# A change to a kernel

A Trainium2 kernel in raw Bass. Each change is traced through the code before it is run; then its result is given, and at the end why.

## The inputs

The reference program's inputs, by name, type and shape:

~~~text
L0_attn_x: float32 [8, 512, 256]
L0_attn_log_A_real: float32 [256, 64]
L0_attn_A_imag: float32 [256, 64]
L0_attn_C_re: float32 [256, 64]
L0_attn_C_im: float32 [256, 64]
L0_attn_log_dt: float32 [256]
L0_attn_D: float32 [256]
L0_attn_ln_w: float32 [256]
L0_attn_ln_b: float32 [256]
L0_ffn_ln_g: float32 [256]
L0_ffn_ln_b: float32 [256]
L0_ffn_rW: float32 [256, 8]
L0_ffn_rb: float32 [8]
L0_ffn_W1: float32 [8, 256, 512]
L0_ffn_b1: float32 [8, 512]
L0_ffn_W2: float32 [8, 512, 256]
L0_ffn_b2: float32 [8, 256]
~~~

## The kernel

This version passes the check below. Parts that the changes do not touch are left out, as marked.

~~~python
import concourse.bass as bass
from concourse import mybir
from concourse.alu_op_type import AluOpType as ALU
F32 = mybir.dt.float32
F32R = mybir.dt.float32r
BF16 = mybir.dt.bfloat16
I32 = mybir.dt.int32
U32 = mybir.dt.uint32
ACT = mybir.ActivationFunctionType
AX = mybir.AxisListType
P = 128
B, T, H, N = 8, 512, 256, 64
E, F = 8, 512
EPS = 1e-5
KT = T // P
QN, PN = 32, 16
QH, PH = QN // 2, PN // 2
GROUP = 4
REGION = B * T + P
LAG = 3
TILES = 2 * B * T // P + E - 1
ROWS = E * REGION
ROUND = 12582912.0
TURN = 6.283185
W = H + 2
TRASH = 2 * B * T
UNROLL = 6
KB = 1024
BASE = 16512
class Seq:
    def __init__(self, eng, sem):
        self.eng, self.sem, self.n = eng, sem, 0
    def inc(self, ins):
        ins.then_inc(self.sem, 1)
        self.n += 1
    def wait(self):
        self.eng.wait_ge(self.sem, self.n)
TAB = E * E + 2 * (TILES + 1)
def program(nc, x, fwd_tab, inv_tab, lag_tab, swap_in, phase_in, ident_in, upper_in, tile_tab, lar, aim, cre, cim,
            ldt, d_skip, ln_w, ln_b, ffn_g, ffn_b, r_w, r_b, w1, b1, w2, b2, out, dbg=None):
    sems = {}
    def sem(name):
        if name not in sems:
            sems[name] = nc.alloc_semaphore(name)
        return sems[name]
    def at(name, shape, dt, off):
        return nc.alloc_sbuf_tensor_at(name, shape, dt, offset=BASE + off)
    o0 = 128 * KB + 64
    vq = at("vq", [P, H, QN], F32, 0)
    tq = at("tq", [P, QH, H], F32, o0 + 12 * KB)
    vp = at("vp", [P, PN, H], F32, 32 * KB)
    mag_p = at("mag_p", [P, PN, H], F32, 48 * KB)
    mag_q = at("mag_q", [P, QN, H], F32, 96 * KB)
    xs = [at(f"xs{b}", [P, 4, H], F32, k * KB) for b, k in enumerate((80, 84, 88, 92, 96, 100, 112, 116))]
    kf = at("kf", [P, 2, KT, H], F32, 104 * KB)
    zn = [at(f"zn{i}", [P, 4, W], F32, 120 * KB + 4 * i * 4 * W) for i in range(2)]
    zn += [at(f"zn{i}", [P, 4, W], F32, o0 + 4 * (i - 2) * 4 * W) for i in (2, 3)]
    xn = at("xn", [P, 4, H], F32, o0)
    pm = [at(f"pm{i}", [P, 2, 2, H], F32, o0 + (4 + 4 * i) * KB) for i in range(2)]
    ft = at("ft", [P, 2, 2, T], F32, o0 + 12 * KB)
    it = at("it", [P, 2, KT, 2 * P], F32, o0 + 20 * KB)
    yf = [at(f"yf{i}", [P, 2, KT, H], F32, o0 + (28 + 8 * i) * KB) for i in range(2)]
    lag = at("lag", [P, KT, 2 * KT, P], F32, 64 * KB)
    tmp = [at(f"tmp{i}", [P, 2, 2, H], F32, o0 + (44 + 4 * i) * KB) for i in range(2)]
    s_sb = at("s_sb", [P, 2, H], F32, o0 + 52 * KB)
    r = at("r", [P, 4, H], F32, o0 + 54 * KB)
    o = at("o", [P, 4, H], F32, o0 + 58 * KB)
    dl = at("dl", [P, 4, H], F32, o0 + 62 * KB)
    zt = at("zt", [P, 2, T], F32, o0 + 66 * KB)
    lwb = at("lwb", [P, 2, H], F32, o0 + 70 * KB)
    turn_p = at("turn_p", [P, PH, H], F32, o0 + 28 * KB)
    turn_q = at("turn_q", [P, QH, H], F32, o0 + 36 * KB)
    by_re = at("by_re", [P, PH, H], F32, o0 + 36 * KB)
    by_im = at("by_im", [P, PH, H], F32, o0 + 44 * KB)
    k_t = at("k_t", [P, KT, H], F32, o0 + 58 * KB)
    qt = at("qt", [P, 2, H], F32, o0 + 59 * KB)
    raw = at("raw", [P, 4, 2, N], F32, o0 + 62 * KB)
    ang = at("ang", [P, 4, 2, N], F32, o0 + 64 * KB)
# ... lines 79 to 84 left out
    upper_f = at("upper_f", [P, 2, P], F32, o0 + 61 * KB)
    phase = at("phase", [P, 2], F32, c0 + 1024)
    rnd = at("rnd", [P, 1], F32, c0 + 1056)
    dtv = at("dtv", [P, 2, 2], F32, c0 + 1536)
# ... lines 89 to 114 left out
    d_rep = at("d_rep", [P, H], F32, o0 + 72 * KB)
# ... lines 116 to 149 left out
    psum = nc.alloc_psum_tensor("psum", [P, 8 * 512], F32)
    def bank(n, w=1):
        return psum[:, 512 * n:512 * (n + w)]
    fw = [[bank(2 * i + c).rearrange("p (k h) -> p k h", k=2) for c in range(2)] for i in range(2)]
    iv = [bank(4 + c) for c in range(2)]
    tp = [bank(6), bank(7)]
    tp_last = {B - 2: [bank(2), bank(3)], B - 1: [bank(0), bank(1)]}
    ps_z = [bank(7 * i)[:, 0:256].rearrange("p (k t) -> p k t", k=2) for i in range(2)]
    ps_h = [bank(1 + i) for i in range(2)]
    ps_t = [bank(3 + i).rearrange("p (k t) -> p k t", k=4) for i in range(2)]
    ps_y = [bank(5 + i)[:, 0:H] for i in range(2)]
    k_out = [bank(4 * (1 - ht), 4).rearrange("p (g c) -> p g c", g=P // GROUP) for ht in range(2)]
    def wide_bank(n):
        return bank(2 + n % 6).rearrange("p (s h) -> p s h", s=2)
    def k_block(ht, j, to):
        return (k_t[32 * to:32 * to + 32, :, ht * P:(ht + 1) * P].rearrange("p l (g j) -> p l g j", j=GROUP)[:, :, :, j],
                k_out[ht][32 * j:32 * j + 32, :, PN * j:PN * j + PN].rearrange("p g (l c) -> p l g c", c=4)[:, :, :, to])
    def w_at(e, c, at_, n):
        return ws[:, bass.ds(e, 1), c, at_:at_ + n].rearrange("p a n -> p (a n)")
    z_rows = nc.dram_tensor("z_rows", [ROWS, W], F32, kind="Internal").ap()
    y_rows = nc.dram_tensor("y_rows", [TRASH + P, H], F32, kind="Internal").ap()
    x1_dram = nc.dram_tensor("x1_dram", [P, B, 4, H], F32, kind="Internal").ap()
    def rep(a, parts=P):
        return bass.AP(a.tensor, a.offset, [[0, parts]] + [list(q) for q in a.ap])
    def hn(a):
        return a.rearrange("(t p) n -> p t n", p=P)
    def steps(step):
        for n in range(-1, B + LAG):
            step(n)
    def gate(eng):
        eng.sem_inc(sem(f"gate_{eng.engine.name}"), 1)
    class Row:
        def __init__(self, n, k):
            self.b, self.live, self.par = n + k, 0 <= n + k < B, (n + k) % 2
        def first(self, n=1):
            return self.b < n
    loaded = {}
    def tiles(eng, part):
        loaded[eng.engine.name] = {}
        for i in range(-2, 3):
            part(i, i % 2, i)
        with eng.Fori(0, (TILES - 5) // UNROLL) as j:
            loaded[eng.engine.name] = {}
            for u in range(UNROLL):
                part(j * UNROLL + (3 + u), (1 + u) % 2, u)
        loaded[eng.engine.name] = {}
        for i in range(TILES - 2, TILES + 1):
            part(i, i % 2, i)
    def load_expert(eng, e):
        eng.dma_start(w_raw[e][:, 0:1024].rearrange("p (k f) -> p k f", k=2),
                      w1[e].rearrange("(k p) f -> p k f", p=P)).then_inc(sem(f"in_w{e}"), 16)
        eng.dma_start(w_raw[e][:, 1024:2048].rearrange("p (k f) -> p k f", k=4),
                      w2[e].rearrange("(k p) f -> p k f", p=P)).then_inc(sem(f"in_w{e}"), 16)
    def back(n):
        return n * -1 + (B - 1)
    ps_mix = [bank(2 * i, 2) for i in range(2)]
    def route(b):
        return tp_last.get(b, tp)
    def buf(b):
        return b % 2 if b < 6 else b - 4
    def live(t):
        return not isinstance(t, int) or 0 <= t < TILES
    def expert(eng, t, u):
        if u not in loaded[eng.engine.name]:
            loaded[eng.engine.name][u] = eng.value_load(tab[0:1, 1, bass.ds(t, 1)], min_val=0, max_val=E - 1)
        return loaded[eng.engine.name][u]
    def early(t, n=1):
        return isinstance(t, int) and t < n
    with nc.Block() as block:
        @block.sync
        def _(sp):
# ... lines 221 to 224 left out
            sp.dma_start(ident[:, :], ident_in).then_inc(sem("in_modes"), 16)
            sp.dma_start(phase[:, :], phase_in).then_inc(sem("in_modes"), 16)
            sp.dma_start(raw[:, 2], hn(cre)).then_inc(sem("in_coef"), 16)
            sp.dma_start(raw[:, 3], hn(cim)).then_inc(sem("in_coef"), 16)
            sp.dma_start(swap[:, :, :], swap_in).then_inc(sem("in_swap"), 16)
            sp.dma_start(upper_f[:, :, :], upper_in).then_inc(sem("in_upper"), 16)
            sp.dma_start(d_rep[:, :], rep(d_skip)).then_inc(sem("in_small"), 16)
            sp.dma_start(lwb[:, 0, :], rep(ln_w)).then_inc(sem("in_small"), 16)
            sp.dma_start(lwb[:, 1, :], rep(ln_b)).then_inc(sem("in_small"), 16)
# ... lines 234 to 240 left out
            for b in (0, 1):
                sp.dma_start(xs[b][:, :, :], x[:, b]).then_inc(sem("in_x"), 16)
            sp.dma_start(lag[:, :, :, :], lag_tab).then_inc(sem("in_lag"), 16)
            for b in (2, 3):
                sp.dma_start(xs[b][:, :, :], x[:, b]).then_inc(sem("in_x2"), 16)
# ... lines 246 to 251 left out
            for e in range(5):
                if e == 4:
                    sp.wait_ge(sem("kf_mm"), 2)
                load_expert(sp, e)
            def store_x1(lo, hi):
                for b in range(lo, hi):
                    sp.wait_ge(sem("x1_ready"), b + 1)
                    sp.dma_start(x1_dram[:, b], xs[b][:, :, :]).then_inc(sem("x1_stored"), 16)
                sp.wait_ge(sem("x1_stored"), 16 * hi)
# ... lines 261 to 286 left out
            def load_z(t, par):
                row = sp.value_load(tab[0:1, 0, bass.ds(t, 1)], min_val=0, max_val=ROWS - P)
                if not (isinstance(t, int) and t < 2):
                    sp.wait_ge(sem("tz_mm"), t - 1)
                    sp.wait_ge(sem("dest_ready"), t - 1)
                sp.dma_start(z_in[par][:, :], z_rows[bass.ds(row, P), :]).then_inc(sem(f"z_in{par}"), 16)
# ... lines 293 to 320 left out
        def _(act):
            seq = Seq(act, sem("act_seq"))
            def sigma(row, slot):
                act.wait_ge(sem(f"var{slot}"), row.b + 1)
                if not row.first():
                    act.wait_ge(sem(USES[slot]), row.b)
                nc.scalar.activation(sd[:, slot, :], mv[slot][:, :, 1], ACT.Sqrt, bias=eps[:, slot // 3:slot // 3 + 1],
                                     scale=1.0 + EPS if slot == 3 else 1.0).then_inc(sem(f"sd{slot}"), 1)
            def normalise(new):
                act.wait_ge(sem("st_x"), new.b + 1)
                if not new.first():
                    act.wait_ge(sem("pm_ready"), 2 * new.b)
                for k in range(4):
                    last = nc.scalar.activation(xn[:, k], xs[new.b][:, k], ACT.Identity, bias=rs[:, 0, 4 + k:5 + k],
                                                scale=rs[:, 0, k:k + 1])
                last.then_inc(sem("xn_ready"), 1)
            act.wait_ge(sem("in_modes"), 80)
            nc.scalar.activation(dtv[:, 1, :], dtv[:, 0, :], ACT.Exp)
            nc.scalar.activation(raw[:, 0], raw[:, 0], ACT.Exp).then_inc(sem("k_exp"), 1)
            act.wait_ge(sem("k_ua"), 1)
            nc.scalar.activation(sm[:, 0], quant[:, 1, :, 0, :], ACT.Tanh, scale=0.5).then_inc(sem("k_tanh"), 1)
            act.wait_ge(sem("k_tr"), 1)
            nc.scalar.copy(qt[:, :, :], bank(0).rearrange("p (q h) -> p q h", q=2)).then_inc(sem("k_qt"), 1)
            act.wait_ge(sem("k_qt"), 1)
            act.wait_ge(sem("k_ang"), 1)
            nc.scalar.activation(ang[:, :, :, :], ang[:, :, :, :], ACT.Sin, scale=TURN).then_inc(sem("k_trig"), 1)
            for i in range(QH):
                last = nc.scalar.activation(tq[:, i], qt[:, 0], ACT.Identity, bias=phase[:, 0:1], scale=i + 0.5)
                if i % 8 == 7:
                    last.then_inc(sem("k_yq"), 1)
            act.wait_ge(sem("k_yp"), 1)
            act.wait_ge(sem("one"), 1)
            nc.scalar.activation(turn_p[:, :, :], vp[:, PH:PN], ACT.Identity, bias=rnd[:, 0:1]).then_inc(sem("k_kp"), 1)
            for u in range(2):
                act.wait_ge(sem("k_yq"), u + 1)
                nc.scalar.activation(turn_q[:, 8 * u:8 * u + 8], tq[:, 8 * u:8 * u + 8], ACT.Identity,
                                     bias=rnd[:, 0:1]).then_inc(sem("k_kq"), 1)
            act.wait_ge(sem("k_fp"), 1)
            nc.scalar.activation(turn_p[:, :, :], vp[:, PH:PN], ACT.Sin, scale=-TURN).then_inc(sem("k_sin_p"), 1)
            for u in range(2):
                act.wait_ge(sem("k_fq"), u + 1)
                qs = slice(8 * u, 8 * u + 8)
                nc.scalar.activation(tq[:, qs], tq[:, qs], ACT.Sin, scale=-TURN).then_inc(sem("k_sin_q"), 1)
            for i in range(PN):
                last = nc.scalar.activation(mag_p[:, i], qt[:, 1], ACT.Exp, scale=float(QN * coarse(i)))
            last.then_inc(sem("k_mag_p"), 1)
            for i in range(QN):
                last = nc.scalar.activation(mag_q[:, i], qt[:, 1], ACT.Exp, scale=float(fine(i)))
                if i % 8 == 7:
                    last.then_inc(sem("k_mag_q"), 1)
            act.wait_ge(sem("one"), 1)
            sigma(Row(-2, 2), 0)
            normalise(Row(-2, 2))
            sigma(Row(-1, 2), 0)
            normalise(Row(-1, 2))
            def renormalise(mid):
                sigma(mid, 3)
                act.wait_ge(sem("st_x1"), mid.b + 1)
                if 2 <= mid.b < 6:
                    act.wait_ge(sem(f"scattered{mid.par}"), 64 * (mid.b - mid.par))
                elif mid.b == 6:
                    act.wait_ge(sem("fwd_mm"), 2 * B)
                for k in range(4):
                    last = nc.scalar.activation(zn[buf(mid.b)][:, k, 0:H], xs[mid.b][:, k],
                                                ACT.Identity, bias=rs[:, 3, 4 + k:5 + k], scale=rs[:, 3, k:k + 1])
                last.then_inc(sem("zn_ready"), 1)
            def split_high(e):
                act.wait_ge(sem(f"in_w{e}"), 32)
                nc.scalar.copy(ws[:, e, 0], w_raw[e][:, :]).then_inc(sem("w_high"), 1)
            def step(n):
                new, inv, cur, mid, tail = (Row(n, k) for k in (2, 0, -1, -2, -LAG))
# ... lines 392 to 401 left out
                if tail.live:
# ... lines 403 to 405 left out
                    for k in range(2):
                        nc.scalar.activation(zt[:, k, :], route(tail.b)[k], ACT.Identity, bias=gb[:, 1, k:k + 1],
                                             scale=gb[:, 0, k:k + 1]).then_inc(sem("zt_ready"), 1)
                if new.live and new.b > 1:
                    normalise(new)
                if n == B:
                    renormalise(mid)
                if cur.live:
                    sigma(cur, 1)
                    act.wait_ge(sem("st_o"), cur.b + 1)
                    if not cur.first():
                        act.wait_ge(sem("x1_ready"), cur.b)
                    for k in range(4):
                        last = nc.scalar.activation(dl[:, k], o[:, k], ACT.Identity, bias=rs[:, 1, 4 + k:5 + k],
                                                    scale=rs[:, 1, k:k + 1])
                    last.then_inc(sem("dl_ready"), 1)
                if inv.live:
                    act.wait_ge(sem("inv_mm"), inv.b + 1)
                    if not inv.first():
                        act.wait_ge(sem("r_ready"), inv.b)
                    nc.scalar.copy(s_sb[:, :, :], iv[1].rearrange("p (j h) -> p j h", j=2)).then_inc(sem("s_copied"), 1)
                if mid.live and n != B:
                    renormalise(mid)
                for e in HIGH.get(n, ()):
                    split_high(e)
            for u in range(2):
                act.wait_ge(sem("kf_mm"), u + 1)
                nc.scalar.copy(kf[:, 1, 2 * u:2 * u + 2],
                               bank(6 + u).rearrange("p (k h) -> p k h", k=2)).then_inc(sem(f"kf_ready{u}"), 1)
            steps(step)
            act.wait_ge(sem("pad_set"), 1)
            nc.scalar.activation(rsm[:, 0], stat1[:, :, 1, :], ACT.Sqrt, bias=eps[:, 0:1]).then_inc(sem("rsm_sd"), 1)
            split_high(E - 1)
            act.wait_ge(sem("wsm_sub"), 1)
            nc.scalar.activation(wsm[:, :, :, :], wsm[:, :, :, :], ACT.Exp).then_inc(sem("wsm_exp"), 1)
            def part(i, par, u):
                t, q = i + 2, par
                if live(t):
                    act.wait_ge(sem("tz_mm"), t + 1)
                    if not early(t):
                        act.wait_ge(sem("z_split"), t)
                    for k in range(2):
                        last = nc.scalar.activation(z_f[:, k], ps_z[q][:, k], ACT.Identity, bias=gb[:, 1, k:k + 1],
                                                    scale=gb[:, 0, k:k + 1])
                    last.then_inc(sem("zf_ready"), 1)
                t, q = i, par
                if live(t):
                    act.wait_ge(sem("th_mm"), t + 1)
                    if not early(t, 2):
                        act.wait_ge(sem("l2_mm"), t - 1)
                    nc.scalar.copy(h_hl[q][:, 0], ps_t[q]).then_inc(sem("h_high"), 1)
                t, q = i + 1, 1 - par
                if live(t):
# ... lines 459 to 463 left out
            def base(n):
                b = back(n)
                for k in range(4):
                    last = nc.scalar.activation(acc[:, bass.ds(n, 1), k].rearrange("p a h -> p (a h)"),
                                                x1m[:, bass.ds(b, 1), k].rearrange("p a h -> p (a h)"), ACT.Identity,
                                                bias=rsm[:, 1, bass.ds(b, 1), k], scale=rsm[:, 0, bass.ds(b, 1), k])
                last.then_inc(sem("m_base"), 1)
            def close(b, par):
                act.wait_ge(sem("m_var"), b + 1)
                nc.scalar.activation(rm[:, par, 0, :], mvm[par][:, :, 1], ACT.Sqrt, bias=eps[:, 0:1]).then_inc(sem("m_sd"), 1)
                act.wait_ge(sem("m_rs"), b + 1)
                for k in range(4):
                    row = acc[:, bass.ds(b, 1), k].rearrange("p a h -> p (a h)")
                    last = nc.scalar.activation(row, row, ACT.Identity,
                                                bias=rm[:, par, 2, k:k + 1], scale=rm[:, par, 1, k:k + 1])
                last.then_inc(sem("m_fin"), 1)
# ... lines 480 to 498 left out
        def _(dve):
            seq = Seq(dve, sem("dve_seq"))
            V = nc.vector
            def do(ins, fill=iter(())):
                seq.inc(ins)
                for other in fill:
                    other()
                    break
                seq.wait()
            def stats(src, slot):
                for k in range(4):
                    last = V.bn_stats(st[:, slot, k, :], src(k))
                do(last)
                for k in range(4):
                    last = V.bn_aggr(mv[slot][:, k, :], st[:, slot, k, :])
                last.then_inc(sem(f"var{slot}"), 1)
# ... lines 515 to 523 left out
            def twice(a):
                return a.unsqueeze(1).to_broadcast([P, 2, N])
            def pair(a):
                return a.unsqueeze(1).to_broadcast([P, 2, 2, N])
            for ht in range(2):
                V.tensor_scalar(quant[:, 0, ht], twice(raw[:, 1, ht]), dtv[:, 1, ht:ht + 1], 0.15915494309189535,
                                ALU.mult, ALU.mult)
                last = V.tensor_scalar(quant[:, 1, ht], twice(raw[:, 0, ht]), dtv[:, 1, ht:ht + 1], -1.0,
                                       ALU.mult, ALU.mult)
            last.then_inc(sem("k_ua"), 1)
            dve.wait_ge(sem("k_ua"), 1)
            theta = quant[:, 0, :, 0]
            V.tensor_scalar(ang[:, 0], theta, 0.5, 0.25, ALU.mult, ALU.add)
            V.tensor_scalar(ang[:, 1], theta, 0.5, None, ALU.mult)
            V.tensor_scalar(ang[:, 2], theta, T / 2.0, 0.25, ALU.mult, ALU.add)
            do(V.tensor_scalar(ang[:, 3], theta, T / 2.0, None, ALU.mult))
            do(V.tensor_scalar(sm[:, 10:14], ang[:, :, :, :], ROUND, ROUND, ALU.add, ALU.subtract))
            V.tensor_tensor(ang[:, :, :, :], ang[:, :, :, :], sm[:, 10:14], ALU.subtract).then_inc(sem("k_ang"), 1)
            dve.wait_ge(sem("k_tanh"), 1)
            do(V.tensor_scalar(sm[:, 1], sm[:, 0], -1.0, 1.0, ALU.mult, ALU.add))
            do(V.reciprocal(sm[:, 1], sm[:, 1]))
            V.scalar_tensor_tensor(sm[:, 2], sm[:, 0], 2.0, sm[:, 1], ALU.mult, ALU.mult)
            seq.inc(V.tensor_scalar(sm[:, 3], sm[:, 1], 2.0, None, ALU.mult))
            dve.wait_ge(sem("k_qt"), 1)
            for j in range(PH):
                last = V.tensor_scalar(vp[:, PH + j], qt[:, 0], QN * (j + 0.5), phase[:, 0:1], ALU.mult, ALU.add)
            last.then_inc(sem("k_yp"), 1)
            dve.wait_ge(sem("in_coef"), 32)
            V.tensor_tensor(sm[:, 4:6], raw[:, 0:2], raw[:, 0:2], ALU.mult)
            V.tensor_tensor(sm[:, 6:8], raw[:, 2:4], pair(raw[:, 0]), ALU.mult)
            do(V.tensor_tensor(sm[:, 8:10], raw[:, 2:4], pair(raw[:, 1]), ALU.mult))
            V.tensor_tensor(sm[:, 10], sm[:, 4], sm[:, 5], ALU.add)
            V.tensor_tensor(sm[:, 12], sm[:, 6], sm[:, 9], ALU.subtract)
            do(V.tensor_tensor(sm[:, 13], sm[:, 8], sm[:, 7], ALU.add))
            do(V.reciprocal(sm[:, 10], sm[:, 10]))
            V.scalar_tensor_tensor(sm[:, 12:14], sm[:, 12:14], -2.0, pair(sm[:, 10]), ALU.mult, ALU.mult)
            dve.wait_ge(sem("k_trig"), 1)
            do(V.tensor_tensor(sm[:, 2:4], sm[:, 2:4], ang[:, 0:2], ALU.mult))
            V.tensor_tensor(sm[:, 4:6], sm[:, 2:4], pair(ang[:, 2]), ALU.mult)
            do(V.tensor_tensor(sm[:, 6:8], sm[:, 2:4], pair(ang[:, 3]), ALU.mult))
            V.tensor_tensor(sm[:, 8], sm[:, 4], sm[:, 7], ALU.subtract)
            do(V.tensor_tensor(sm[:, 9], sm[:, 6], sm[:, 5], ALU.add))
            V.tensor_tensor(sm[:, 2:4], sm[:, 8:10], pair(sm[:, 12]), ALU.mult)
            do(V.tensor_tensor(sm[:, 4:6], sm[:, 8:10], pair(sm[:, 13]), ALU.mult))
            def both(a):
                return a.unsqueeze(2).to_broadcast([P, 2, 2, N])
            V.tensor_tensor(quant[:, 2], both(sm[:, 2]), both(sm[:, 5]), ALU.subtract)
            V.tensor_tensor(quant[:, 3], both(sm[:, 4]), both(sm[:, 3]), ALU.add).then_inc(sem("k_quant"), 1)
            dve.wait_ge(sem("k_kp"), 1)
            V.scalar_tensor_tensor(vp[:, PH:PN], turn_p[:, :, :], ROUND, vp[:, PH:PN], ALU.subtract,
                                   ALU.subtract).then_inc(sem("k_fp"), 1)
            for u in range(2):
                dve.wait_ge(sem("k_kq"), u + 1)
                qs = slice(8 * u, 8 * u + 8)
                V.scalar_tensor_tensor(tq[:, qs], turn_q[:, qs], ROUND, tq[:, qs], ALU.subtract,
                                       ALU.subtract).then_inc(sem("k_fq"), 1)
            dve.wait_ge(sem("k_fq"), 2)
            dve.wait_ge(sem("k_sin_p"), 1)
            dve.wait_ge(sem("k_tr"), 2)
            for u in range(PH // 2):
                for c, into in enumerate((by_re, by_im)):
                    V.tensor_tensor(into[:, 2 * u:2 * u + 2], turn_p[:, 2 * u:2 * u + 2],
                                    bank(1)[:, c * H:(c + 1) * H].unsqueeze(1).to_broadcast([P, 2, H]),
                                    ALU.mult).then_inc(sem("k_by"), 1)
            dve.wait_ge(sem("k_mag_p"), 1)
            for n in range(PN // 2):
                dve.wait_ge(sem("k_w"), n + 1)
                at_ = 2 * (n // 2) + PH * (n % 2)
                V.tensor_tensor(vp[:, at_:at_ + 2], mag_p[:, at_:at_ + 2], wide_bank(n), ALU.mult).then_inc(sem("k_pf"), 1)
            dve.wait_ge(sem("k_sin_q"), 2)
            for u in range(4):
                dve.wait_ge(sem("k_mag_q"), u + 1)
                qs = slice(8 * u, 8 * u + 8)
                into = vq[:, :, qs].rearrange("p h q -> p q h")
                wave = tq[:, 8 * (u % 2):8 * (u % 2) + 8]
                if u < 2:
                    V.scalar_tensor_tensor(into, wave, phase[:, 1:2], mag_q[:, qs], ALU.mult,
                                           ALU.mult).then_inc(sem("k_qf"), 1)
                else:
                    V.tensor_tensor(into, wave, mag_q[:, qs], ALU.mult).then_inc(sem("k_qf"), 1)
            dve.wait_ge(sem("in_upper"), 16)
            V.tensor_copy(upper[:, :, :], upper_f[:, :, :]).then_inc(sem("upper_set"), 1)
            def mult(row, u):
                if row.first():
                    dve.wait_ge(sem("kf_mm"), u + 1)
                    for k in range(2):
                        last = V.tensor_tensor(kf[:, 0, 2 * u + k], bank(4 + u)[:, k * H:(k + 1) * H], d_rep[:, :], ALU.add)
                    last.then_inc(sem(f"kf_ready{u}"), 1)
                    dve.wait_ge(sem(f"kf_ready{u}"), 2)
                n, par = row.b * 2 + u, row.par
                dve.wait_ge(sem("fwd_mm"), n + 1)
                if not row.first():
                    dve.wait_ge(sem("yf_ready"), 2 * n - 2)
                if not row.first(2):
                    dve.wait_ge(sem("inv_mm"), row.b - 1)
                re, im = fw[u]
                ks = slice(2 * u, 2 * u + 2)
                V.tensor_tensor(yf[par][:, 0, ks], re, kf[:, 0, ks], ALU.mult)
                V.tensor_tensor(tmp[u][:, 0], im, kf[:, 1, ks], ALU.mult)
                V.tensor_tensor(yf[par][:, 1, ks], re, kf[:, 1, ks], ALU.mult)
                V.tensor_tensor(tmp[u][:, 1], im, kf[:, 0, ks], ALU.mult).then_inc(sem("mult_done"), 1)
            def inverse(row, slot):
                dve.wait_ge(sem(f"sd{slot}"), row.b + 1)
                return V.reciprocal(rs[:, slot, 0:4], sd[:, slot, :])
            def scales(new):
                if not new.first():
                    dve.wait_ge(sem("xn_ready"), new.b)
                do(inverse(new, 0))
                V.scalar_tensor_tensor(rs[:, 0, 4:8], mv[0][:, :, 0], -1.0, rs[:, 0, 0:4], ALU.mult,
                                       ALU.mult).then_inc(sem("st_x"), 1)
            def split_low(e):
                dve.wait_ge(sem("w_high"), e + 1)
                V.tensor_tensor(ws[:, e, 1], w_raw[e][:, :], ws[:, e, 0].bitcast(F32), ALU.subtract).then_inc(sem("w_low"), 1)
            def choose(row, fill):
                dve.wait_ge(sem("lg_mm"), row.b + 1)
# ... lines 639 to 668 left out
            def step(n):
                new, nxt, cur, mid, tail = (Row(n, k) for k in (2, 1, -1, -2, -LAG))
                def mid_statistics():
                    for k in range(4):
                        last = V.bn_aggr(mv[3][:, k, :], st[:, 3, k, :])
                    last.then_inc(sem("var3"), 1)
                def mid_scales():
                    if not mid.first():
                        dve.wait_ge(sem("zn_ready"), mid.b)
                    do(inverse(mid, 3))
                    V.tensor_copy(stat1[:, mid.b], mv[3][:, :, :].rearrange("p k c -> p c k"))
                    V.scalar_tensor_tensor(rs[:, 3, 4:8], mv[3][:, :, 0], -1.0, rs[:, 3, 0:4], ALU.mult,
                                           ALU.mult).then_inc(sem("st_x1"), 1)
                def mid_now():
                    dve.wait_ge(sem("x1_ready"), mid.b + 1)
                    for k in range(4):
                        last = V.bn_stats(st[:, 3, k, :], xs[mid.b][:, k])
                    do(last)
                    mid_statistics()
                    mid_scales()
                if cur.live:
                    dve.wait_ge(sem("s_copied"), cur.b + 1)
                    c = iv[0].rearrange("p (j h) -> p j h", j=2)
                    V.tensor_tensor(r[:, 0:2], c, s_sb[:, :, :], ALU.add)
                    V.tensor_tensor(r[:, 2:4], c, s_sb[:, :, :], ALU.subtract).then_inc(sem("r_ready"), 1)
                    dve.wait_ge(sem("r_ready"), cur.b + 1)
                    stats(lambda k: r[:, k], 2)
# ... lines 696 to 743 left out
            for ht in range(2):
                dve.wait_ge(sem("k_mm"), ht + 1)
                for j in range(GROUP):
                    for to in range(4):
# ... lines 748 to 764 left out
            NT = TILES + 1
# ... lines 766 to 773 left out
            do(V.scalar_tensor_tensor(tf[0:1, 0], tf[0:1, 1], -float(P), tf[0:1, 2], ALU.mult, ALU.add))
            V.tensor_scalar(tab[:, 0], tf[0:1, 0], padf[:, E - 1:E], None, ALU.min).then_inc(sem("tab_ready"), 1)
            for e in LOW[B + LAG]:
                split_low(e)
            V.tensor_tensor(wsm[:, :, :, :], mx_all[:, :, :, :], mx_all[:, :, :, 0:1].to_broadcast([P, B, 4, E]),
                            ALU.subtract).then_inc(sem("wsm_sub"), 1)
            dve.wait_ge(sem("rsm_sd"), 1)
            do(V.reciprocal(rsm[:, 0], rsm[:, 0]))
# ... lines 782 to 796 left out
            def part(i, par, u):
                t, q = i + 2, par
                if live(t):
# ... lines 800 to 810 left out
                    V.tensor_tensor(z_hl[q][:, 1], z_f[:, :, :], z_hl[q][:, 0].bitcast(F32),
                                    ALU.subtract).then_inc(sem("z_split"), 1)
                t, q = i + 1, 1 - par
                if live(t):
# ... lines 815 to 821 left out
                if live(t):
                    dve.wait_ge(sem("h_high"), t + 1)
                    V.tensor_tensor(h_hl[q][:, 1], ps_t[q], h_hl[q][:, 0].bitcast(F32),
                                    ALU.subtract).then_inc(sem("h_split"), 1)
                t, q = i - 1, 1 - par
                if live(t):
# ... lines 828 to 836 left out
            def mix(b, par):
                dve.wait_ge(sem("m_base"), b + 1)
                dve.wait_ge(sem("m_sum"), b + 1)
                row = acc[:, bass.ds(b, 1)].rearrange("p a k h -> p (a k h)")
                V.tensor_tensor(row, row, ps_mix[par], ALU.add).then_inc(sem("m_mixed"), 1)
                dve.wait_ge(sem("m_mixed"), b + 1)
                gate(dve)
                for k in range(4):
                    last = V.bn_stats(st[:, par, k, :], acc[:, bass.ds(b, 1), k].rearrange("p a h -> p (a h)"))
                last.then_inc(sem("m_stat"), 1)
                dve.wait_ge(sem("m_stat"), b + 1)
                gate(dve)
                for k in range(4):
                    last = V.bn_aggr(mvm[par][:, k, :], st[:, par, k, :])
                last.then_inc(sem("m_var"), 1)
            def scale(b, par):
                dve.wait_ge(sem("m_sd"), b + 1)
                V.reciprocal(rm[:, par, 1, :], rm[:, par, 0, :]).then_inc(sem("m_inv"), 1)
                dve.wait_ge(sem("m_inv"), b + 1)
                V.scalar_tensor_tensor(rm[:, par, 2, :], mvm[par][:, :, 0], -1.0, rm[:, par, 1, :], ALU.mult,
                                       ALU.mult).then_inc(sem("m_rs"), 1)
            def add(n):
                dve.wait_ge(sem("m_fin"), n + 1)
                row = acc[:, bass.ds(n, 1)]
                V.tensor_tensor(row, row, x1m[:, bass.ds(back(n), 1)], ALU.add).then_inc(sem("m_out"), 1)
# ... lines 862 to 879 left out
        def _(pool):
            G = nc.gpsimd
            def combine(row, u):
                n, par = row.b * 2 + u, row.par
                pool.wait_ge(sem("mult_done"), n + 1)
                ks = slice(2 * u, 2 * u + 2)
                G.tensor_tensor(yf[par][:, 0, ks], yf[par][:, 0, ks], tmp[u][:, 0],
                                ALU.subtract).then_inc(sem("yf_ready"), 1)
                G.tensor_tensor(yf[par][:, 1, ks], yf[par][:, 1, ks], tmp[u][:, 1],
                                ALU.add).then_inc(sem("yf_ready"), 1)
            def fold(new):
                pool.wait_ge(sem("xn_ready"), new.b + 1)
                if not new.first(2):
                    pool.wait_ge(sem("fwd_mm"), 2 * (new.b - 1))
                G.tensor_tensor(pm[new.par][:, 0], xn[:, 0:2], xn[:, 2:4], ALU.add).then_inc(sem("pm_ready"), 1)
                G.tensor_tensor(pm[new.par][:, 1], xn[:, 0:2], xn[:, 2:4], ALU.subtract).then_inc(sem("pm_ready"), 1)
            def split_low(e):
                pool.wait_ge(sem("w_high"), e + 1)
                G.tensor_tensor(ws[:, e, 1], w_raw[e][:, :], ws[:, e, 0].bitcast(F32), ALU.subtract).then_inc(sem("w_low"), 1)
            def step(n):
                new, nxt, cur, tail = (Row(n, k) for k in (2, 1, -1, -LAG))
# ... lines 901 to 911 left out
                if tail.live:
                    pool.wait_ge(sem("pos_ready"), tail.b + 1)
                    pool.wait_ge(sem("zn_ready"), tail.b + 1)
                    for c in range(2):
                        for k in range(4):
                            pool.indirect_dma_start(
                                z_rows, bass.IndirectOffsetOnAxis(ap=pos[tail.par][:, c, k:k + 1], axis=0),
                                zn[buf(tail.b)][:, k], None).then_inc(sem(f"scattered{buf(tail.b)}"), 16)
            fold(Row(-2, 2))
            fold(Row(-1, 2))
# ... lines 922 to 924 left out
            def scatter_y(t, q):
                pool.wait_ge(sem("y_ready"), t + 1)
                if not early(t):
                    pool.wait_ge(sem(f"y_out{1 - q}"), (t + q) * 8)
                gate(pool)
                pool.indirect_dma_start(y_rows, bass.IndirectOffsetOnAxis(ap=dst[q][:, 0:1], axis=0),
                                        y_sb[q][:, :], None).then_inc(sem(f"y_out{q}"), 16)
            scatter_y(0, 0)
            with pool.Fori(0, (TILES - 1) // 2) as j:
                scatter_y(j * 2 + 1, 1)
                scatter_y(j * 2 + 2, 0)
            def weights(n, par):
                if not early(n, 2):
                    pool.wait_ge(sem("m_sum"), n - 1)
                w = wgt[:, 0:2, bass.ds(back(n), 1)].rearrange("p c a k -> p c (a k)")
                G.tensor_tensor(diag[par][:, :, :, :], ident[:, :].unsqueeze(1).unsqueeze(1).to_broadcast([P, 2, 4, P]),
                                w.unsqueeze(3).to_broadcast([P, 2, 4, P]), ALU.mult).then_inc(sem("m_diag"), 1)
# ... lines 942 to 949 left out
        def _(pe):
            TE = nc.tensor
            for q in range(4):
                if q % 2 == 0:
                    pe.wait_ge(sem("k_quant" if q else "k_ua"), 1)
                for ht in range(2):
                    last = TE.transpose(bank(0, 2)[:, q * H + ht * P:q * H + ht * P + P],
# ... lines 957 to 960 left out
            for n in range(PN // 2):
# ... lines 962 to 966 left out
                TE.matmul(wide_bank(n), swap[:, 1 + plus], by_im[:, 2 * u:2 * u + 2], start=False,
                          stop=True).then_inc(sem("k_w"), 1)
            pe.wait_ge(sem("k_pf"), PN // 2)
            pe.wait_ge(sem("k_qf"), 4)
            for ht in range(2):
                for g in range(P // GROUP):
                    hs = slice(ht * P + g * GROUP, ht * P + (g + 1) * GROUP)
                    last = TE.matmul(k_out[ht][:, g], vq[:, hs, :].rearrange("p j q -> p (j q)"),
                                     vp[:, :, hs].rearrange("p s j -> p j s"), start=True, stop=True)
                last.then_inc(sem("k_mm"), 1)
            def fwd(row, u):
                n = row.b * 2 + u
                pe.wait_ge(sem("pm_ready"), 2 * row.b + 2)
                if not row.first():
                    pe.wait_ge(sem("mult_done"), n - 1)
                for c in range(2):
                    for k in range(2):
                        kt = 2 * u + k
                        for t in range(2):
                            last = TE.matmul(fw[u][c][:, k], ft[:, c, t, kt * P:(kt + 1) * P], pm[row.par][:, c, t],
                                             start=t == 0, stop=t == 1)
                last.then_inc(sem("fwd_mm"), 1)
            pe.wait_ge(sem("in_lag"), 16)
            for ht in range(2):
                pe.wait_ge(sem("kt_dve"), ht + 1)
                for u in range(2):
                    for g in (2 * u, 2 * u + 1, KT + 2 * u, KT + 2 * u + 1):
                        for l in range(KT):
                            last = TE.matmul(bank(4, 4)[:, g * H + ht * P:g * H + ht * P + P], lag[:, l, g, :],
                                             k_t[:, l, ht * P:ht * P + P], start=l == 0, stop=l == KT - 1)
                    if ht:
                        last.then_inc(sem("kf_mm"), 1)
            pe.wait_ge(sem("in_tab"), 32)
            fwd(Row(-1, 1), 0)
            fwd(Row(-1, 1), 1)
            def inverse(row, j):
                if row.first():
                    for u in range(2):
                        pe.wait_ge(sem(f"kf_ready{u}"), 2)
                pe.wait_ge(sem("yf_ready"), 4 * row.b + 4)
                if not row.first():
                    pe.wait_ge(sem("r_ready"), row.b)
                for c in range(2):
                    for k in range(KT):
                        last = TE.matmul(iv[c][:, j * H:(j + 1) * H], it[:, c, k, j * P:(j + 1) * P],
                                         yf[row.par][:, c, k], start=k == 0, stop=k == KT - 1)
                if j == 1:
                    last.then_inc(sem("inv_mm"), 1)
            def turn(row):
                pe.wait_ge(sem("zn_ready"), row.b + 1)
                if 0 < row.b < B - 2:
                    pe.wait_ge(sem("pos_ready"), row.b)
                for k in range(2):
                    for q in range(4):
                        last = TE.transpose(route(row.b)[k][:, q * P:(q + 1) * P],
                                            zn[buf(row.b)][:, q, k * P:(k + 1) * P], ident[:, :])
                last.then_inc(sem("zt_mm"), 1)
# ... lines 1024 to 1058 left out
            pe.wait_ge(sem("carry_ready"), B)
            TE.matmul(tp[1][:, 0:E], upper[:, 1, :], carry_b[:, :], start=True, stop=True).then_inc(sem("cnt_mm"), 1)
            def part(i, par, u):
                e1 = expert(pe, i + 1, u + 1) if live(i + 1) else 0
# ... lines 1063 to 1105 left out
            def mix(n, par):
                pe.wait_ge(sem("m_diag"), n + 1)
                pe.wait_ge(sem(f"y1_in{par}"), n * 8 + 16 - 8 * par)
                pe.wait_ge(sem(f"y0_in{par}"), n * 8 + 16 - 8 * par)
                if not early(n, 2):
                    pe.wait_ge(sem("m_mixed"), n - 1)
                for k in range(4):
                    for c in (1, 0):
                        last = TE.matmul(ps_mix[par][:, k * H:(k + 1) * H], diag[par][:, c, k],
                                         ya[:, bass.ds(n, 1), c, k].rearrange("p a h -> p (a h)"),
                                         start=c == 1, stop=c == 0)
                last.then_inc(sem("m_sum"), 1)
            pe.wait_ge(sem("y_ready"), TILES)
            mix(0, 0)
            mix(1, 1)
            with pe.Fori(1, B // 2) as j:
                mix(j * 2, 0)
                mix(j * 2 + 1, 1)
def fine(i):
    return QH - 1 - i if i < QH else i
def coarse(i):
    return PH - 1 - i if i < PH else i
HIGH = {3: (0,), 4: (1,), 5: (2,), 6: (3,), 7: (4,), 9: (5,), 10: (6,)}
LOW = {9: (0,), 10: (1,), B + LAG: (4, 5, 6, 7)}
LOW_POOL = {B + LAG: (2, 3)}
USES = ("st_x", "st_o", "st_r", "st_x1")
def consts():
    import numpy as np
    t = np.arange(T // 2)
    k = np.arange(T)
    ang = np.pi / 2048 * (((2 * k[None, :] + 1) * (2 * t[:, None] - 511)) % 4096)
    f = np.stack([np.cos(ang), -np.sin(ang)])
    fwd = f.reshape(2, 2, P, T).transpose(2, 0, 1, 3)
    inv = (f / T).transpose(0, 2, 1).reshape(2, KT, P, T // 2).transpose(2, 0, 1, 3)
    l = np.arange(T)
    a2 = np.pi / 1024 * (((2 * k[None, :] + 1) * l[:, None]) % 2048)
    g = np.stack([np.cos(a2), -np.sin(a2)])
    rows = np.array([QN * coarse(i // QN) + fine(i % QN) for i in range(T)])
    lag = g[:, rows].reshape(2, KT, P, KT, P).transpose(2, 1, 0, 3, 4).reshape(P, KT, 2 * KT, P)
    phase = np.stack([np.repeat([.25, 0], N), np.repeat([1, -1], N)], 1)
    z, one = np.zeros((N, N)), np.eye(N)
    swap = np.stack([np.block([[one, z], [z, -one]]), np.block([[z, -one], [one, z]]), np.block([[z, -one], [-one, z]])], 1)
    up = np.stack([np.triu(np.ones((P, P)), 1), np.ones((P, P))], 1)
    nt = TILES + 1
    tile = np.concatenate([np.tile(np.concatenate([np.tril(np.ones((E, E))).ravel(), np.arange(nt), P * np.arange(nt)]),
                                   (P, 1)), np.arange(P * B * 4).reshape(P, B * 4)], 1)
    return [np.ascontiguousarray(a, dtype=np.float32) for a in (fwd, inv, lag, swap, phase, np.eye(P), up, tile)]
_INS = ["log_A_real", "A_imag", "C_re", "C_im", "log_dt", "D", "ln_w", "ln_b"]
_FFN = ["ln_g", "ln_b", "rW", "rb", "W1", "b1", "W2", "b2"]
def kernel(**inputs):
    import numpy as np
    import concourse.bacc as bacc
    from concourse.bass_utils import run_bass_kernel_spmd
    x = np.asarray(inputs["L0_attn_x"])
    half = [x[:, :T // 2], x[:, :T // 2 - 1:-1]]
    x = np.concatenate([a.reshape(B, 2, P, H) for a in half], 1).transpose(2, 0, 1, 3)
    arrays = [x, *consts()]
    arrays += [inputs[f"L0_attn_{n}"] for n in _INS] + [inputs[f"L0_ffn_{n}"] for n in _FFN]
    nc = bacc.Bacc("TRN2", target_bir_lowering=False, num_devices=1)
    given, args = {}, []
    for i, a in enumerate(arrays):
        name = f"in_{i}_dram"
        given[name] = np.ascontiguousarray(a)
        args.append(nc.dram_tensor(name, given[name].shape, mybir.dt.from_np(given[name].dtype), kind="ExternalInput").ap())
    out = nc.dram_tensor("out_dram", (P, B, 4, H), F32, kind="ExternalOutput").ap()
# ... lines 1171 to 1175 left out
~~~

## The check

Each version is built for the chip and then run in the instruction-level simulator with its race detector on. The run must end, and the outputs must be finite and agree with the reference within bounds. A version can fail by a data race, a semaphore race, a deadlock, NaN or inf, wrong values, a read of memory that it has not written, or a refusal by the build. The simulator fills memory that was never written with NaN and refuses most reads of bytes that still belong to an earlier tile. The race detector takes semaphore waits and drains, with what follows from them, as order. Queue order serves between TensorE's matmuls and transposes, except in the row-tile case below; on another engine it does not order a compute instruction's write after an earlier compute instruction's read, whatever the distance. It also counts as data races, when nothing orders them, two engines on one PSUM bank and 32-partition quadrant, reads included; two matmuls from different row tiles of one tiling mode into one bank and quadrant; and two Pool instructions in which different Q7 cores both read or both write the same 16 partitions, the cores being counted from each operand's start partition. A wait on an engine's compute instruction covers its earlier compute instructions. Most reads of SBUF or PSUM bytes last written under another tensor's name are refused, padding included.

## Change 1, to the kernel above

~~~diff
--- before.py
+++ after.py
@@ -60,7 +60,8 @@
     ft = at("ft", [P, 2, 2, T], F32, o0 + 12 * KB)
     it = at("it", [P, 2, KT, 2 * P], F32, o0 + 20 * KB)
     yf = [at(f"yf{i}", [P, 2, KT, H], F32, o0 + (28 + 8 * i) * KB) for i in range(2)]
-    lag = at("lag", [P, KT, 2 * KT, P], F32, 64 * KB)
+    lag = at("lag", [P, KT, 4, P], F32, 64 * KB)
+    even = at("even", [P, 2, 2, H], F32, o0 + 36 * KB)
     tmp = [at(f"tmp{i}", [P, 2, 2, H], F32, o0 + (44 + 4 * i) * KB) for i in range(2)]
     s_sb = at("s_sb", [P, 2, H], F32, o0 + 52 * KB)
     r = at("r", [P, 4, H], F32, o0 + 54 * KB)
@@ -162,8 +163,12 @@
     def wide_bank(n):
         return bank(2 + n % 6).rearrange("p (s h) -> p s h", s=2)
     def k_block(ht, j, to):
-        return (k_t[32 * to:32 * to + 32, :, ht * P:(ht + 1) * P].rearrange("p l (g j) -> p l g j", j=GROUP)[:, :, :, j],
-                k_out[ht][32 * j:32 * j + 32, :, PN * j:PN * j + PN].rearrange("p g (l c) -> p l g c", c=4)[:, :, :, to])
+        return (k_t[32 * to:32 * to + 32, :, ht * P:(ht + 1) * P].rearrange("p (a b) (g j) -> p a b g j", b=2, j=GROUP)[:, :, :, :, j],
+                k_out[ht][32 * j:32 * j + 32, :, PN * j:PN * j + PN].rearrange("p g (a c b) -> p a b g c", a=2, c=4, b=2)[:, :, :, :, to])
+    def of_parity(odd):
+        return (0, 3) if odd else (1, 2)
+    def kf_bank(odd, g):
+        return bank(4 + 2 * odd, 2)[:, g * H:(g + 1) * H]
     def w_at(e, c, at_, n):
         return ws[:, bass.ds(e, 1), c, at_:at_ + n].rearrange("p a n -> p (a n)")
     z_rows = nc.dram_tensor("z_rows", [ROWS, W], F32, kind="Internal").ap()
@@ -345,7 +350,7 @@
             act.wait_ge(sem("k_ang"), 1)
             nc.scalar.activation(ang[:, :, :, :], ang[:, :, :, :], ACT.Sin, scale=TURN).then_inc(sem("k_trig"), 1)
             for i in range(QH):
-                last = nc.scalar.activation(tq[:, i], qt[:, 0], ACT.Identity, bias=phase[:, 0:1], scale=i + 0.5)
+                last = nc.scalar.activation(tq[:, i], qt[:, 0], ACT.Identity, bias=phase[:, 0:1], scale=PN * (i + 0.5))
                 if i % 8 == 7:
                     last.then_inc(sem("k_yq"), 1)
             act.wait_ge(sem("k_yp"), 1)
@@ -362,10 +367,10 @@
                 qs = slice(8 * u, 8 * u + 8)
                 nc.scalar.activation(tq[:, qs], tq[:, qs], ACT.Sin, scale=-TURN).then_inc(sem("k_sin_q"), 1)
             for i in range(PN):
-                last = nc.scalar.activation(mag_p[:, i], qt[:, 1], ACT.Exp, scale=float(QN * coarse(i)))
+                last = nc.scalar.activation(mag_p[:, i], qt[:, 1], ACT.Exp, scale=float(fine(i)))
             last.then_inc(sem("k_mag_p"), 1)
             for i in range(QN):
-                last = nc.scalar.activation(mag_q[:, i], qt[:, 1], ACT.Exp, scale=float(fine(i)))
+                last = nc.scalar.activation(mag_q[:, i], qt[:, 1], ACT.Exp, scale=float(PN * coarse(i)))
                 if i % 8 == 7:
                     last.then_inc(sem("k_mag_q"), 1)
             act.wait_ge(sem("one"), 1)
@@ -428,10 +433,9 @@
                     renormalise(mid)
                 for e in HIGH.get(n, ()):
                     split_high(e)
+            act.wait_ge(sem("kf_mm"), 1)
             for u in range(2):
-                act.wait_ge(sem("kf_mm"), u + 1)
-                nc.scalar.copy(kf[:, 1, 2 * u:2 * u + 2],
-                               bank(6 + u).rearrange("p (k h) -> p k h", k=2)).then_inc(sem(f"kf_ready{u}"), 1)
+                nc.scalar.copy(even[:, 1, u], kf_bank(0, 2 + u)).then_inc(sem("kf_even"), 1)
             steps(step)
             act.wait_ge(sem("pad_set"), 1)
             nc.scalar.activation(rsm[:, 0], stat1[:, :, 1, :], ACT.Sqrt, bias=eps[:, 0:1]).then_inc(sem("rsm_sd"), 1)
@@ -546,7 +550,7 @@
             seq.inc(V.tensor_scalar(sm[:, 3], sm[:, 1], 2.0, None, ALU.mult))
             dve.wait_ge(sem("k_qt"), 1)
             for j in range(PH):
-                last = V.tensor_scalar(vp[:, PH + j], qt[:, 0], QN * (j + 0.5), phase[:, 0:1], ALU.mult, ALU.add)
+                last = V.tensor_scalar(vp[:, PH + j], qt[:, 0], j + 0.5, phase[:, 0:1], ALU.mult, ALU.add)
             last.then_inc(sem("k_yp"), 1)
             dve.wait_ge(sem("in_coef"), 32)
             V.tensor_tensor(sm[:, 4:6], raw[:, 0:2], raw[:, 0:2], ALU.mult)
@@ -605,11 +609,24 @@
             V.tensor_copy(upper[:, :, :], upper_f[:, :, :]).then_inc(sem("upper_set"), 1)
             def mult(row, u):
                 if row.first():
-                    dve.wait_ge(sem("kf_mm"), u + 1)
-                    for k in range(2):
-                        last = V.tensor_tensor(kf[:, 0, 2 * u + k], bank(4 + u)[:, k * H:(k + 1) * H], d_rep[:, :], ALU.add)
+                    if u == 0:
+                        dve.wait_ge(sem("kf_mm"), 1)
+                        for k in range(2):
+                            last = V.tensor_tensor(even[:, 0, k], kf_bank(0, k), d_rep[:, :], ALU.add)
+                        seq.inc(last)
+                        seq.wait()
+                        dve.wait_ge(sem("kf_even"), 2)
+                        dve.wait_ge(sem("kf_mm"), 2)
+                    for c in range(2):
+                        for k in range(2):
+                            low, high = (kf_bank(1, 2 * c + k), even[:, c, k])
+                            if u == 0 or c == 1:
+                                last = V.tensor_tensor(kf[:, c, 2 * u + k], low, high,
+                                                       ALU.add if u == 0 else ALU.subtract)
+                            else:
+                                last = V.tensor_tensor(kf[:, c, 2 * u + k], high, low, ALU.subtract)
                     last.then_inc(sem(f"kf_ready{u}"), 1)
-                    dve.wait_ge(sem(f"kf_ready{u}"), 2)
+                    dve.wait_ge(sem(f"kf_ready{u}"), 1)
                 n, par = row.b * 2 + u, row.par
                 dve.wait_ge(sem("fwd_mm"), n + 1)
                 if not row.first():
@@ -989,11 +1006,11 @@
             pe.wait_ge(sem("in_lag"), 16)
             for ht in range(2):
                 pe.wait_ge(sem("kt_dve"), ht + 1)
-                for u in range(2):
-                    for g in (2 * u, 2 * u + 1, KT + 2 * u, KT + 2 * u + 1):
-                        for l in range(KT):
-                            last = TE.matmul(bank(4, 4)[:, g * H + ht * P:g * H + ht * P + P], lag[:, l, g, :],
-                                             k_t[:, l, ht * P:ht * P + P], start=l == 0, stop=l == KT - 1)
+                for odd in range(2):
+                    for g in range(4):
+                        for l in range(2):
+                            last = TE.matmul(kf_bank(odd, g)[:, ht * P:ht * P + P], lag[:, of_parity(odd)[l], g, :],
+                                             k_t[:, of_parity(odd)[l], ht * P:ht * P + P], start=l == 0, stop=l == 1)
                     if ht:
                         last.then_inc(sem("kf_mm"), 1)
             pe.wait_ge(sem("in_tab"), 32)
@@ -1002,7 +1019,7 @@
             def inverse(row, j):
                 if row.first():
                     for u in range(2):
-                        pe.wait_ge(sem(f"kf_ready{u}"), 2)
+                        pe.wait_ge(sem(f"kf_ready{u}"), 1)
                 pe.wait_ge(sem("yf_ready"), 4 * row.b + 4)
                 if not row.first():
                     pe.wait_ge(sem("r_ready"), row.b)
@@ -1122,9 +1139,11 @@
                 mix(j * 2, 0)
                 mix(j * 2 + 1, 1)
 def fine(i):
+    return PH - 1 - i if i < PH else i
+def coarse(i):
     return QH - 1 - i if i < QH else i
-def coarse(i):
-    return PH - 1 - i if i < PH else i
+def lag_of(tile, to, q):
+    return PN * coarse(q) + fine(tile // 2 * PH + 2 * to + tile % 2)
 HIGH = {3: (0,), 4: (1,), 5: (2,), 6: (3,), 7: (4,), 9: (5,), 10: (6,)}
 LOW = {9: (0,), 10: (1,), B + LAG: (4, 5, 6, 7)}
 LOW_POOL = {B + LAG: (2, 3)}
@@ -1132,16 +1151,16 @@
 def consts():
     import numpy as np
     t = np.arange(T // 2)
-    k = np.arange(T)
+    k = np.concatenate([np.arange(T // 2), T - 1 - np.arange(T // 2)])
     ang = np.pi / 2048 * (((2 * k[None, :] + 1) * (2 * t[:, None] - 511)) % 4096)
     f = np.stack([np.cos(ang), -np.sin(ang)])
     fwd = f.reshape(2, 2, P, T).transpose(2, 0, 1, 3)
     inv = (f / T).transpose(0, 2, 1).reshape(2, KT, P, T // 2).transpose(2, 0, 1, 3)
     l = np.arange(T)
-    a2 = np.pi / 1024 * (((2 * k[None, :] + 1) * l[:, None]) % 2048)
-    g = np.stack([np.cos(a2), -np.sin(a2)])
-    rows = np.array([QN * coarse(i // QN) + fine(i % QN) for i in range(T)])
-    lag = g[:, rows].reshape(2, KT, P, KT, P).transpose(2, 1, 0, 3, 4).reshape(P, KT, 2 * KT, P)
+    rows = np.array([lag_of(i // P, i // QN % 4, i % QN) for i in range(T)])
+    a2 = np.pi / 1024 * (((2 * k[None, :T // 2] + 1) * l[:, None]) % 2048)
+    g = np.stack([np.cos(a2), -np.sin(a2)])[:, rows]
+    lag = g.reshape(2, KT, P, 2, P).transpose(2, 1, 0, 3, 4).reshape(P, KT, 4, P)
     phase = np.stack([np.repeat([.25, 0], N), np.repeat([1, -1], N)], 1)
     z, one = np.zeros((N, N)), np.eye(N)
     swap = np.stack([np.block([[one, z], [z, -one]]), np.block([[z, -one], [one, z]]), np.block([[z, -one], [-one, z]])], 1)
~~~

### Trace

1. Hunks in order.
- Allocation: `lag` becomes `[P, KT, 4, P]` at 64 KB. `even` `[P, 2, 2, H]` appears at o0+36 KB.
- `k_block` splits lag tiles as (a b) and columns as (a c b). `of_parity` and `kf_bank` are new, over banks 4-7.
- ACT: scales of `tq`, `mag_p` and `mag_q` change.
- ACT: the `kf[:, 1]` copies become two copies into `even[:, 1]`, with semaphore `kf_even`.
- DVE: the `vp` scale becomes `j + 0.5`. `mult` on row 0 builds `even[:, 0]` and all of `kf`; `kf_ready{u}` now ends at 1.
- PE: lag matmuls run by parity, two terms each. `inverse` waits for `kf_ready{u}` at 1.
- Host: `fine` and `coarse` change, `lag_of` is added, and the `k` order, `rows` and `lag` change.

2. Space. `lag` is 4·4·128·4 = 8 KB, so 64 to 72 KB, inside its old range. `even` is 4·256·4 = 4 KB, at o0+36 to 40 KB. Printed neighbours there are `turn_q`, `by_re` (both 36 to 44) and `yf[1]` (36 to 44). `tmp[0]` starts at 44. The allocations at lines 79-84 and 89-114 are left out.

3. Is the old data in `even`'s bytes finished with? `turn_q` is read by DVE before `k_fq`, and DVE waits `k_fq` at 2 before it writes `by_re`. PE reads `by_re` in the `k_w` matmuls. ACT writes `even[:, 1, u]` after `act.wait_ge(sem("kf_mm"), 1)`, an increment on a later PE matmul; the Trainium skill's TensorE page says matmuls complete in program order. DVE writes `even[:, 0]` behind the same value. All old readers are covered.

4. Can `yf[1]` overwrite `even` too soon? `yf[1]` is first written for row 1. The last read of `even` is in `mult(row 0, 1)`, whose last `kf` write increments `kf_ready1`. DVE then waits `dve.wait_ge(sem(f"kf_ready{u}"), 1)`, which covers all four operations. So the row 1 writes follow a completion wait, not mere queue order. Pool's writes of `yf[1]` follow `mult_done`. Ordered.

5. Who writes `even` before its reads? ACT writes `even[:, 1, 0]` and `[:, 1, 1]`, each incrementing `kf_even`, and DVE waits for 2. DVE writes `even[:, 0, 0]` and `[:, 0, 1]`, then `seq.inc(last)` and `seq.wait()`. All four blocks exist, under the name `even`. The u = 1 branch has no new wait, but it runs after the u = 0 one on the same engine, and those waits have passed.

6. PSUM. `kf_bank(0, g)`: g 0,1 in bank 4, g 2,3 in bank 5. `kf_bank(1, g)`: banks 6 and 7. At `kf_mm` = 1, PE has finished ht 1, odd 0 and may be writing 6 and 7. DVE reads `kf_bank(0, k)`, bank 4; ACT reads `kf_bank(0, 2 + u)`, bank 5. These are three disjoint sets. DVE reads 6 and 7 only after `kf_mm` at 2. PE's next work, `fwd`, writes banks 0-3.

7. When is bank 4 or 5 rewritten? `inverse` on row 0 waits `kf_ready0` and `kf_ready1` at 1. The first of these follows DVE's wait on `kf_even` 2, so ACT's bank 5 reads are over, and DVE's bank 4 reads are over through `seq.wait()`. Banks 6 and 7 are read through u = 1, before `kf_ready1`; the first `turn` needs `zn_ready`, which comes after the inverse. No collision.

8. Accumulation bits. Each 128-column group has l = 0 with start and l = 1 without, back to back. A start clears the bank's bits but not the data, and no other group is open. Earlier halves stay intact.

9. Does the removed ACT wait for `kf_mm` 2 expose anything? ACT's later writes in `steps` include `s_sb` after `inv_mm`, `dl` after `st_o`, `zt` behind the forward chain, and `zn` after `st_x1`. `inv_mm` follows `kf_ready1`, hence `kf_mm` 2. `normalise` for row 2 touches `xn`, which no lag matmul reads. Lines 392-401 are left out. SP's expert 4 load still waits for 2, and the count is still 2.

10. Deadlock? DVE waits `kf_even` 2. ACT gives it after `kf_mm` 1 and after its two first normalisations, the place where the old copies stood. PE reaches `kf_mm` without any `kf_ready`. `kf_ready{u}` receives one increment, and its printed waits, on DVE and PE, ask for 1. No cycle.

11. Layout of the lag tiles. The k matmul yields column `PN*j + s`, with s = 8a + 2c + b. `k_block` puts it in tile 2a + b, partition 32·to + q, c = to. `lag_of` gives `tile // 2 * PH + 2 * to + tile % 2`, the same s. Tile 0, to 0: s = 0, fine 7, odd. Tile 1: s = 1, fine 6, even. Tile 2: s = 8, even. Tile 3: s = 9, odd. At to = 3: s = 6 gives fine 1, s = 7 gives 0, s = 14 and 15 stay. `PN*coarse` is even, so `of_parity` (1,2) and (0,3) are right. Both operands have shape [32, 2, 2, 32], three free dimensions, which fit the four-pair operand layout of the Trainium skill's SBUF page. The instructions using it (748-764) are left out.

12. Do the factors match the lags? s < 8: fine(s) − 7.5 = −(s + 0.5); s ≥ 8: (s−8) + 0.5, matching the `vp` scale `j + 0.5`. For q: coarse(q) − 15.5 = ±(i + 0.5), times 16, matching `tq`. The centre is 16·15.5 + 7.5 = 255.5; formerly 32·7.5 + 15.5 = 255.5. So the unchanged `ang` constants T/2 and 0.5 still hold. Magnitudes use fine(s) and 16·coarse(q), sum l. The signs of the two halves go by index and are unchanged. Largest angle multiplier is 248 against 240 before, with the same rounding reduction.

13. Combination. For k' = 511 − k the angle is πl − θl. Cosine becomes (−1)^l cos, so even − odd. The −sin part becomes odd − even. In code `low` is the odd sum and `high` the even one: u = 0 adds; u = 1, c = 1 gives `low - high`; c = 0 gives `high - low`. All agree. `d_rep` enters `even[:, 0]`, so both halves get +D once.

14. Frequency order. `k` is 0..255, then 511 down to 256. `kf[:, c, 2 + k]` is the mirror of 128k + column, that same order. `fwd` and `inv` both come from `f` with this k. `lag` transposes to (p, l tile, c, k tile, column), so g = 2c + k, as `kf_bank(1, 2 * c + k)` reads. The table's shape (128, 4, 4, 128) equals the SBUF tile's.

15. Operands: every new `tensor_tensor` has at most one PSUM input. All matmul outputs are 128 columns within one bank. `kf` is written wholly by DVE; its bytes lay in `mag_q`, last read before `k_qf`, which PE awaited before `kf_mm`.

16. Weighing. No printed line gives a fault. The riskiest new access is `even` over `by_re` and `yf[1]`; it is closed at the front by `act.wait_ge(sem("kf_mm"), 1)` and at the back by `dve.wait_ge(sem(f"kf_ready{u}"), 1)`. What remains is the omitted copy code around `k_block` and the unseen allocations. The forecast is a pass.

Verdict before the run: it passes the check (chance of passing: 88 in 100).

### Result

The version passed the check. It also gave the right result on a Trainium2 chip.

## Why change 1 passed

A near version failed with a data race:

~~~text
RaceCondition: Single-core race (core 0)
WRITE(w_raw4_142) without proper synchronization with prior op WRITE(even_75) which is DVE instruction #138, but this WRITE is only synchronized with DVE instructions through #137. The current op is SDMA packets on HWDGE queue of SP (qSPDynamicHW) engines 0,1,2,3,4,5,6,7,8,9,10,11,12,13,14,15 (#36 on engine 0).
Prior Instruction I-1643 : DVE TensorTensor wait:S[kf_mm]>=1 out=[dt.float32@even_75_set:[[1024, 128], [1, 256]]] in=[dt.float32@psum_set+2048:[[4096, 128], [1, 256]], dt.float32@d_rep_131_set:[[256, 128], [1, 256]]] op=AluOpType.add 
[cut]
~~~

From that version to this one (the hunks that bear on the fault; 7 others are left out):

~~~diff
--- before.py
+++ after.py
@@ -62,5 +62,5 @@
     yf = [at(f"yf{i}", [P, 2, KT, H], F32, o0 + (28 + 8 * i) * KB) for i in range(2)]
     lag = at("lag", [P, KT, 4, P], F32, 64 * KB)
-    even = at("even", [P, 2, 2, H], F32, 72 * KB)
+    even = at("even", [P, 2, 2, H], F32, o0 + 36 * KB)
     tmp = [at(f"tmp{i}", [P, 2, 2, H], F32, o0 + (44 + 4 * i) * KB) for i in range(2)]
     s_sb = at("s_sb", [P, 2, H], F32, o0 + 52 * KB)
~~~

The easiest place to break was the home of the new `even` buffer, which needs bytes that nothing else touches while it is live. This version puts it at `o0 + 36 * KB`, over `turn_q`, `by_re` and `yf[1]`. The older readers are finished, because ACT and DVE write `even` only after `kf_mm` reaches 1, a later PE matmul than those that read `by_re`. The next writer, row 1 of `yf[1]`, comes on DVE after `dve.wait_ge(sem(f"kf_ready{u}"), 1)`, whose increment sits on the last read of `even`.

The near version had `even` at `72 * KB`. Its message names the DMA write of `w_raw4_142` against DVE's write of `even_75`. SP issues that load after `sp.wait_ge(sem("kf_mm"), 2)`, which counts PE matmuls. That is enough for PE's reads of `lag`, but DVE's `even` work itself begins only at `kf_mm` 1, and PE reaches `kf_mm` 2 without waiting for that work, so `kf_mm` at 2 does not show it finished. The message says this: SP is synchronised with DVE only through #137, and the `even` write is #138. The line `even = at("even", [P, 2, 2, H], F32, o0 + 36 * KB)` removes the overlap. The rule, from the message and the check, is that a wait orders only what its increments follow. The address of `w_raw` is left out; the overlap is known from the message.

The trace in hindsight. Steps 3 and 4 decided it: they close the new home of `even` before and after its use. Step 2 is false in "`turn_q`, `by_re` (both 36 to 44)": `turn_q` is `[P, QH, H]` with QH = 16, hence 16 KB, from 36 to 52; only `by_re` is 8 KB. The closure in step 3 still holds, since it rests on `k_fq` and not on the size. Step 9 noted that the expert 4 load waits for 2, but did not ask whether that wait covers the DVE and ACT accesses to `even`; it needs to only where the bytes overlap. Steps 2, 9, 11 and 16 touched left-out lines. The run settles those doubts: neither the unseen allocations nor the copies around `k_block` break the check.

To carry over. When a change adds a scratch buffer over reused bytes, check for each later writer of those bytes, DMA loads included, that its wait follows the engines that now use the scratch, and not only the engine that used the old tenant.
